# A change to a kernel

A Trainium2 kernel in raw Bass. Each change is traced through the code before it is run; then its result is given, and at the end why.

## The inputs

From the reference program:

~~~python
kernel_name = 'mk_xattn_ffn_d1_seqx_r2_861f9f'
~~~

The reference program's inputs, by name, type and shape:

~~~text
x: float32 [2, 2048, 512]
ctx_1024: float32 [2, 77, 512]
L0_xattn_Wq: float32 [512, 512]
L0_xattn_bq: float32 [512]
L0_xattn_Wk: float32 [512, 512]
L0_xattn_bk: float32 [512]
L0_xattn_Wv: float32 [512, 512]
L0_xattn_bv: float32 [512]
L0_xattn_Wo: float32 [512, 512]
L0_xattn_bo: float32 [512]
L0_ffn_w_gate: float32 [1408, 512]
L0_ffn_w_up: float32 [1408, 512]
L0_ffn_w_down: float32 [512, 1408]
~~~

## The kernel

This version passes the check below. Parts that the changes do not touch are left out, as marked.

~~~python
from contextlib import ExitStack
import concourse.bass as bass
from concourse import mybir
F32 = mybir.dt.float32
F32R = mybir.dt.float32r
BF16 = mybir.dt.bfloat16
I16 = mybir.dt.int16
ACT = mybir.ActivationFunctionType
ALU = mybir.AluOpType
AX = mybir.AxisListType
P = 128
B, SEQ, E = 2, 2048, 512
CTX = 77
HEADS, HD = 16, 32
FF = 1408
EC = E // P
FC = FF // P
T = B * SEQ // P
TB = SEQ // P
SCALE = float(HD) ** -0.5
# ... lines 21 to 28 left out
VW = HD + 1
# ... lines 30 to 35 left out
QMAX = 6.0
TINY = 1e-12
TIES_DOWN = 1.0 - 2.0 ** -23
EXP_MASK = 0x7F80
# ... lines 40 to 45 stand in the diff
def valid(t):
    return not isinstance(t, int) or 0 <= t < T
def reached(value):
    return not isinstance(value, int) or value > 0
def bcast(ap, n):
    return ap.unsqueeze(2).to_broadcast([ap.shape[0], ap.shape[1], n])
def blocks(ap):
    return ap.rearrange("p (b k) -> p b k", k=BLK)
class Quant:
    def __init__(self, ctx, nc, name, n):
        nb = n // BLK
        sb = lambda s, shape, dt=F32: ctx.enter_context(nc.sbuf_tensor(f"{name}_{s}", shape, dt))
        sem = lambda s: ctx.enter_context(nc.semaphore(f"{name}_{s}"))
        self.amax, self.scale = sb("amax", [P, nb]), sb("scale", [P, nb])
        self.inv, self.ninv = sb("inv", [P, nb]), sb("ninv", [P, nb])
        self.z, self.magic = sb("z", [P, n]), sb("magic", [P, n], BF16)
        self.amax_ready, self.scale_ready = sem("amax_ready"), sem("scale_ready")
        self.inv_ready, self.ninv_ready = sem("inv_ready"), sem("ninv_ready")
        self.z_ready, self.shifted_ready = sem("z_ready"), sem("shifted_ready")
        self.magic_ready, self.sum_ready, self.grid_ready = sem("magic_ready"), sem("sum_ready"), sem("grid_ready")
    def block_max(self, v, src):
        v.tensor_reduce(self.amax[:], blocks(src), AX.X, ALU.max, apply_absolute_value=True).then_inc(self.amax_ready, 1)
    def block_scale(self, v, done, factor=1.0 / QMAX):
        v.wait_ge(self.amax_ready, done)
        v.tensor_scalar(self.scale[:], self.amax[:], factor, TINY, ALU.mult, ALU.max).then_inc(self.scale_ready, 1)
    def invert(self, v, done):
        v.wait_ge(self.scale_ready, done)
        v.reciprocal(self.inv[:], self.scale[:]).then_inc(self.inv_ready, 1)
    def negate(self, v, done, factor=1.0):
        v.wait_ge(self.inv_ready, done)
        v.tensor_scalar(self.ninv[:], self.inv[:], factor, -TIES_DOWN, ALU.mult, ALU.mult).then_inc(self.ninv_ready, 1)
    def divide(self, v, done, src):
        v.wait_ge(self.ninv_ready, done)
        v.tensor_tensor(blocks(self.z[:]), blocks(src), bcast(self.ninv[:], BLK), ALU.mult).then_inc(self.z_ready, 1)
    def shift(self, s, done):
        s.wait_ge(self.z_ready, done)
        s.activation(self.magic[:], self.z[:], ACT.Copy, scale=ULP_SHIFT).then_inc(self.shifted_ready, 1)
    def make_magic(self, v, done):
        v.wait_ge(self.shifted_ready, done)
        v.tensor_scalar(self.magic[:].bitcast(I16), self.magic[:].bitcast(I16), EXP_MASK, HALF_BIT,
                        ALU.bitwise_and, ALU.bitwise_or).then_inc(self.magic_ready, 1)
    def add_magic(self, v, done):
        v.wait_ge(self.magic_ready, done)
        v.scalar_tensor_tensor(out=self.z[:], in0=self.magic[:], scalar=ULP_FLOOR, in1=self.z[:],
                               op0=ALU.max, op1=ALU.add).then_inc(self.sum_ready, 1)
    def take_magic(self, v, done):
        v.wait_ge(self.sum_ready, done)
        v.scalar_tensor_tensor(out=self.z[:], in0=self.magic[:], scalar=ULP_FLOOR, in1=self.z[:],
                               op0=ALU.max, op1=ALU.subtract).then_inc(self.grid_ready, 1)
    def rescale(self, v, done, out):
        v.wait_ge(self.grid_ready, done)
        return v.tensor_tensor(blocks(out), blocks(self.z[:]), bcast(self.scale[:], BLK), ALU.mult)
def split_matmuls(pe, out, pairs, rhs_slice=None):
    n = len(pairs)
    last = None
    for i, (lh, ll, rh, rl) in enumerate(pairs):
        pe.matmul(out, lh, rh, start=(i == 0), stop=False)
# ... lines 103 to 118 stand in the diff
        sem = lambda name: ctx.enter_context(nc.semaphore(name))
        TP = 3
        ident = k.ident
        ident16 = sb("ident16", [P, P], BF16)
# ... lines 123 to 125 left out
        wqh, wql = sb("wqh", [P, EC, E], F32R), sb("wql", [P, EC, E], F32R)
        bqc = sb("bqc", [P, EC])
        bkc = sb("bkc", [P, EC])
# ... lines 129 to 147 stand in the diff
            w_nat = [ssb(f"w_nat{i}", [P, EC, E]) for i in range(2)]
            wkt, wvt = ssb("wkt", [P, EC, E]), ssb("wvt", [P, EC, E])
            cin = ssb("cin", [CTX, B, E])
            ctxT = ssb("ctxT", [P, EC, B, CTX])
            brow = ssb("brow", [1, 2, E])
            bias_nat = ssb("bias_nat", [EC, 2, P])
            tp = sps("tp", [P, TP, E])
            kp = sps("kp", [P, 2, 512])
            vp = sps("vp", [P, 2, 512])
        q = sb("q", [P, E])
# ... lines 158 to 163 left out
        x1 = sb("x1", [P, 2, E])
        woh, wol = sb("woh", [P, EC, E], F32R), sb("wol", [P, EC, E], F32R)
        att = sb("att", [P, E])
        ath, atl = sb("ath", [P, EC, P], F32R), sb("atl", [P, EC, P], F32R)
        wd_out = sb("wd_out", [P, 2, 2, E], F32R)
        q_ps = ps("q_ps", [P, 512])
        s_ps = ps("s_ps", [P, S_BANKS, 512])
        o_ps = ps("o_ps", [P, 2, 512])
        w_ps = ps("w_ps", [P, 512])
        w_loaded, in_loaded = [sem(f"w_loaded{i}") for i in range(4)], sem("in_loaded")
        ident_zero, ident_ready, const_ready = sem("ident_zero"), sem("ident_ready"), sem("const_ready")
        wt_done, wth_ready, wtl_ready = sem("wt_done"), sem("wth_ready"), sem("wtl_ready")
        small_done, small_ready = sem("small_done"), sem("small_ready")
        k_done, kbd_ready = sem("k_done"), sem("kbd_ready")
        v_done, v_ready = sem("v_done"), sem("v_ready")
        bo_done, bo_ready = sem("bo_done"), sem("bo_ready")
        zeroed, pool_consts = sem("zeroed"), sem("pool_consts")
        stats_ready, mv_ready, veps_ready, rstd_ready, xn_ready = (sem(n) for n in (
            "stats_ready", "mv_ready", "veps_ready", "rstd_ready", "xn_ready"))
        xb_ready = sem("xb_ready")
        xnT_done, xnh_ready, xnl_ready = sem("xnT_done"), sem("xnh_ready"), sem("xnl_ready")
        q_done, q_copied, qT_done, q_ready = sem("q_done"), sem("q_copied"), sem("qT_done"), sem("q_ready")
        s_done, smax_ready, nsmax_ready, probs_ready = (sem(n) for n in ("s_done", "smax_ready", "nsmax_ready", "probs_ready"))
# ... lines 187 to 195 stand in the diff
        LOOPS = [(4, TB), (TB + 1, GU_PIECES - 2), (GU_PIECES, T - 2)]
        def run(eng, iteration):
            a = 0
            for lo, hi in LOOPS + [(LAST + 1, LAST + 1)]:
                for one in range(a, lo):
                    iteration(one, one + 2)
                if lo < hi:
                    with eng.Fori(lo, hi) as i:
                        iteration(i, i + 2, down=(lo >= GU_PIECES))
# ... lines 205 to 210 stand in the diff
            def load(t):
                if reached(t):
                    sp.wait_ge(x_loaded, 16 * t)
                sp.dma_start(xin[:, t % RING, :], x_t[t]).then_inc(x_loaded, 16)
            def store(t):
                sp.wait_ge(x1_ready, t + 1)
                if reached(t):
                    sp.wait_ge(x1_stored, 16 * t)
                sp.dma_start(x1_t[t], x1[:, t % 2, :]).then_inc(x1_stored, 16)
            def load_piece(n):
                if n >= 2:
                    sp.wait_ge(wquant.z_ready, n - 1)
                if n >= 1:
                    sp.wait_ge(piece_loaded, 16 * n)
                if n < GU_PIECES:
                    src = (w_gate, w_up)[n // FC].rearrange("(f p) d -> f p d", p=P)[n % FC]
                    dst = w_in[:, n % 2, :]
                else:
                    c = n - GU_PIECES
                    src = w_down.rearrange("(r p) f -> p r f", p=P)[:, :, c * P:(c + 1) * P]
# ... lines 231 to 252 left out
            load_weight(2, Wq)
            load_piece(1)
            load(1)
            load_weight(3, Wo)
            sp.wait_ge(v_ready, B)
            sp.wait_ge(zeroed, 2)
            for c in range(PV_CHUNKS):
                rows, h0, h1 = pv_chunk(c)
                for h in range(h0, h1 + 1):
                    lo, hi = max(h * CTX, c * P), min((h + 1) * CTX, c * P + rows)
                    sp.dma_start(vbd[lo - c * P:hi - c * P, :, :, c, (h - h0) * VW:(h - h0 + 1) * VW],
                                 vext[lo - h * CTX:hi - h * CTX, :, :, h, :]).then_inc(v_placed, 16)
            for t in range(2, RING):
                load(t)
            load_piece(2)
            load_piece(3)
            for t in range(T):
                if t + 4 < PIECES:
                    load_piece(t + 4)
# ... lines 272 to 281 stand in the diff
                pool.wait_ge(mv_ready, t + 1)
                if reached(t):
                    pool.wait_ge(rstd_ready, t)
                pool.tensor_tensor(veps[:], mv[:, 1:2], k.eps[:], ALU.add).then_inc(veps_ready, 1)
                pool.wait_ge(veps_ready, t + 1)
                pool.tensor_tensor(rstd[:], veps[:], k.half_neg[:], ALU.pow).then_inc(rstd_ready, 1)
                pool.wait_ge(xn_ready, t + 1)
                pool.tensor_tensor(xin[:, t % RING, :], xin[:, t % RING, :], bo_all[:], ALU.add).then_inc(xb_ready, 1)
            pool.memset(ident[:], 0.0).then_inc(ident_zero, 1)
            pool.memset(mask[:], 0.0).then_inc(ident_zero, 1)
            pool.wait_ge(ident_zero, 2)
            pool.affine_select(out=ident[:], in_=ident[:], compare_op=ALU.not_equal, fill=1.0, base=0,
# ... lines 294 to 297 left out
            pool.memset(k.half_neg[:], -0.5).then_inc(const_ready, 1)
            pool.memset(k.eps[:], LN_EPS).then_inc(pool_consts, 1)
            pool.memset(k.minus_one[:], -1.0).then_inc(pool_consts, 1)
            pool.memset(k.over_qmax[:], 1.0 / QMAX).then_inc(pool_consts, 1)
# ... lines 302 to 304 left out
            pool.wait_ge(const_ready, 4)
            pool.wait_ge(pool_consts, 3)
            pool.wait_ge(bo_ready, 1)
# ... lines 308 to 313 stand in the diff
                pe.wait_ge(w_loaded[i], 16)
                for d in range(EC):
                    n = i * EC + d
# ... lines 317 to 320 left out
                    for c in range(EC):
                        last = pe.transpose(tp[:, n % TP, c * P:(c + 1) * P], w_nat[i % 2][:, c, d * P:(d + 1) * P], ident[:])
                    last.then_inc(wt_done, 1)
            def biases():
                pe.wait_ge(ident_ready, 1)
                pe.wait_ge(in_loaded, 16 * 5)
                for b in range(B):
                    for c in range(EC):
                        pe.transpose(kp[:, b, c * P:c * P + CTX], cin[:, b, c * P:(c + 1) * P], ident[0:CTX, 0:CTX])
                for i in range(2):
                    last = pe.transpose(vp[:, 0, 8 * i:8 * i + EC], bias_nat[:, i, :], ident[0:EC, 0:EC])
                last.then_inc(small_done, 1)
                pe.wait_ge(const_ready, 4)
                pe.matmul(vp[:, 1, :], ones[:], brow[:, 1, :], start=True, stop=True).then_inc(bo_done, 1)
            def keys():
                pe.wait_ge(small_ready, 3)
                pe.wait_ge(wth_ready, EC)
                for c in range(EC):
                    for d in range(EC):
                        last = pe.matmul(kp[:, c // 2, (c % 2) * 256:(c % 2) * 256 + B * CTX],
# ... lines 341 to 362 left out
            def transpose_q(a):
                pe.wait_ge(q_copied, a + 1)
                for c in range(EC):
                    last = pe.transpose(q_ps[:, c * P:(c + 1) * P], q[:, c * P:(c + 1) * P], ident[:])
                last.then_inc(qT_done, 1)
            def transpose_piece(n):
# ... lines 369 to 371 left out
                for c in range(4):
                    last = pe.transpose(xn_ps[:, c * P:(c + 1) * P], w_q[:, c * P:(c + 1) * P], ident[:])
                last.then_inc(wT_done, 1)
            def transpose_att(t):
# ... lines 376 to 378 left out
                for c in range(EC):
                    last = pe.transpose(w_ps[:, c * P:(c + 1) * P], att[:, c * P:(c + 1) * P], ident[:])
                last.then_inc(atT_done, 1)
            def transpose_probs(t):
                pe.wait_ge(probs_ready, S_BANKS * (t + 1))
                for i in range(2 * PV_CHUNKS):
# ... lines 385 to 387 left out
                    last = pe.transpose(s_ps[0:rows, i // 4, (i % 4) * P:(i % 4 + 1) * P], probs[:, at:at + rows], ident[:])
                    if i % 4 == 3 or i == 2 * PV_CHUNKS - 1:
                        last.then_inc(pT_done, 1)
            def transpose_xn(t):
                pe.wait_ge(xn_ready, t + 1)
                pe.wait_ge(wl_ready, t + 1 if not isinstance(t, int) else min(t + 1, PIECES))
                for c in range(EC):
                    last = pe.transpose(xn_ps[:, c * P:(c + 1) * P], xn[:, c * P:(c + 1) * P], ident[:])
# ... lines 396 to 401 left out
            def scores(a):
# ... lines 403 to 409 left out
                for i, (c, h0, h1) in enumerate(S_PARTS):
# ... lines 411 to 415 left out
                    last = pe.matmul(out, qt[:, c, :], kbd[:, b, c, (h0 % 4) * CTX:(h0 % 4 + h1 - h0) * CTX],
# ... lines 417 to 419 left out
            def probs_v(t):
# ... lines 421 to 426 left out
                for half in range(2):
                    for c in range(PV_CHUNKS):
                        rows, h0, h1 = pv_chunk(c)
                        i = half * PV_CHUNKS + c
                        last = pe.matmul(o_ps[:, half, h0 * VW:(h1 + 1) * VW], probsT[0:rows, i, :],
                                         vbd[0:rows, b, half, c, 0:(h1 - h0 + 1) * VW],
                                         start=(c == 0), stop=(c == PV_CHUNKS - 1), skip_group_check=True)
                    last.then_inc(pv_done, 1)
            def iteration(a, n, down=None):
# ... lines 436 to 447 left out
                if valid(a):
                    scores(a)
                if valid(a - 1):
# ... lines 451 to 456 stand in the diff
            keys()
            iteration(-2, 0)
            values()
# ... lines 460 to 464 left out
        def _(act):
            def att_high(t):
                act.wait_ge(atT_done, t + 1)
                if reached(t):
                    act.wait_ge(wo_done, t)
                act.activation(ath[:].rearrange("p c k -> p (c k)"), w_ps[:], ACT.Copy).then_inc(ath_ready, 1)
            def q_copy(t):
                act.wait_ge(q_done, t + 1)
                if reached(t):
                    act.wait_ge(qT_done, t)
                act.activation(q[:], q_ps[:], ACT.Copy).then_inc(q_copied, 1)
# ... lines 476 to 487 left out
            def probs_copy(t):
                if reached(t):
                    act.wait_ge(pv_done, 2 * t)
                for bank in range(S_BANKS):
                    n0, n1 = 4 * bank, min(4 * bank + 4, 2 * PV_CHUNKS)
                    act.wait_ge(pT_done, S_BANKS * t + bank + 1)
                    act.activation(probsT[:, n0:n1, :].rearrange("p c k -> p (c k)"), s_ps[:, bank, 0:(n1 - n0) * P],
                                   ACT.Copy).then_inc(pT_ready, 1)
            def xn_high(t):
                act.wait_ge(xnT_done, t + 1)
                if reached(t):
                    act.wait_ge(q_done, t)
                act.activation(xnh[:].rearrange("p c k -> p (c k)"), xn_ps[:], ACT.Copy).then_inc(xnh_ready, 1)
            def exps(t):
                if reached(t):
                    act.wait_ge(pT_done, S_BANKS * t)
                for bank in range(S_BANKS):
                    act.wait_ge(nsmax_ready, S_BANKS * t + bank + 1)
                    heads = range(bank * S_HEADS, min((bank + 1) * S_HEADS, HEADS))
                    for h in heads:
                        o = (h % S_HEADS) * CTX
                        last = act.activation(probs[:, h * CTX:(h + 1) * CTX], s_ps[:, bank, o:o + CTX], ACT.Exp,
                                              bias=nsmax[:, h:h + 1], scale=SCALE)
# ... lines 511 to 516 stand in the diff
                    att_high(a - 2)
                if valid(a - 1):
# ... lines 519 to 530 stand in the diff
                    act.activation((wkt, wvt, wqh, woh)[i][:, n % EC, :], tp[:, n % TP, :], ACT.Copy).then_inc(wth_ready, 1)
            def values():
                act.wait_ge(const_ready, 4)
                for b in range(B):
                    act.wait_ge(v_done, b + 1)
                    act.activation(vext[:, b, :, :, 0:HD].rearrange("s a h d -> s (a h) d"),
                                   vp[0:CTX, b, :].rearrange("s (h d) -> s h d", d=HD),
                                   ACT.Copy).then_inc(v_ready, 1)
# ... lines 539 to 547 left out
        def _(dve):
# ... lines 549 to 591 left out
            def norm_stats(t):
                dve.wait_ge(x_loaded, 16 * (t + 1))
                dve.bn_stats(stats[:], xin[:, t % RING, :]).then_inc(stats_ready, 1)
                dve.wait_ge(stats_ready, 1)
                dve.wait_ge(stats_ready, t + 1)
                dve.bn_aggr(mv[:], stats[:]).then_inc(mv_ready, 1)
            def norm_apply(t):
                dve.wait_ge(rstd_ready, t + 1)
                if reached(t):
                    dve.wait_ge(xnT_done, t)
                dve.tensor_scalar(xn[:], xin[:, t % RING, :], mv[:, 0:1], rstd[:, 0:1],
                                  ALU.subtract, ALU.mult).then_inc(xn_ready, 1)
            def piece_quantised(n):
                if reached(n):
                    dve.wait_ge(wT_done, n)
                wquant.rescale(dve, n + 1, w_q[:]).then_inc(wq_ready, 1)
            def piece_low(n, down):
                dve.wait_ge(wh_ready, n + 1)
                if down:
                    c = n - GU_PIECES
                    high, low = (wd_out[:, c % 2, i, :].rearrange("p (c k) -> p c k", k=P) for i in range(2))
                else:
                    high, low = (w[:, :, bass.ds(n * P, P)] for w in (k.wguh, k.wgul))
                dve.tensor_tensor(low, xn_ps[:].rearrange("p (c k) -> p c k", k=P), high.bitcast(F32),
                                  ALU.subtract).then_inc(wl_ready, 1)
# ... lines 617 to 627 stand in the diff
                    wquant.negate(dve, n + 1)
                    wquant.divide(dve, n + 1, w)
                if valid(a):
                    q_bias(a)
# ... lines 632 to 655 stand in the diff
                dve.wait_ge(small_done, 1)
                dve.tensor_copy(ctxT[:].rearrange("p c b s -> p b c s"),
                                kp[:].rearrange("p b (c s) -> p b c s", s=P)[:, :, :, 0:CTX]).then_inc(small_ready, 1)
# ... lines 659 to 662 left out
            def keys():
# ... lines 664 to 666 left out
                for b in range(B):
                    for i in range(4):
                        r = slice(i * HD, (i + 1) * HD)
                        last = dve.tensor_tensor(
                            kbd[r, b, :, i * CTX:(i + 1) * CTX],
                            kp[r].rearrange("p a (c s) -> p (a c) s", c=2)[:, :, b * CTX:(b + 1) * CTX],
                            bcast(bkc[r, :], CTX), ALU.add)
                last.then_inc(kbd_ready, 1)
            def weight_low(i):
                hi, lo = ((wqh, wql), (woh, wol))[i - 2]
                for n in range(i * EC, (i + 1) * EC):
                    dve.wait_ge(wth_ready, n + 1)
                    dve.tensor_tensor(lo[:, n % EC, :], tp[:, n % TP, :], hi[:, n % EC, :].bitcast(F32),
                                      ALU.subtract).then_inc(wtl_ready, 1)
            biases()
            iteration(-2, 0)
            keys()
            iteration(-1, 1)
# ... lines 685 to 735 stand in the diff
            for a in range(LOOP_TO, LAST + 1):
                iteration(a)
# ... lines 738 to 790 stand in the diff
                split_matmuls(pe, g_ps[:, c % 2, 0:GU_N], [
                    (xqh[:, d, :], xql[:, d, :], k.wguh[:, d, cols], k.wgul[:, d, cols]) for d in range(EC)
                ]).then_inc(gate_done, 1)
            def up(t, c):
                cols = slice(FF + c * GU_N, FF + (c + 1) * GU_N)
                if reached(GU * t + c - 1):
                    pe.wait_ge(hid_ready, GU * t + c - 1)
                split_matmuls(pe, u_ps[:, c % 2, 0:GU_N], [
                    (xqh[:, d, :], xql[:, d, :], k.wguh[:, d, cols], k.wgul[:, d, cols]) for d in range(EC)
                ]).then_inc(up_done, 1)
            def transpose_hq(t, g):
                pe.wait_ge(hq_ready, t + 1)
                if reached(NG * t + g - 1):
                    pe.wait_ge(hql_ready, NG * t + g - 1)
                c0, c1 = HQ_GROUPS[g]
                for c in range(c0, c1):
                    last = pe.transpose(hq_ps[:, g % 2, c - c0, :], hidq[:, c * P:(c + 1) * P], ident[:])
                last.then_inc(hqT_done, 1)
            def down(t):
# ... lines 810 to 813 left out
                for g, (c0, c1) in enumerate(HQ_GROUPS):
                    pe.wait_ge(hqh_ready, NG * t + g + 1)
                    pe.wait_ge(hql_ready, NG * t + g + 1)
                    for c in range(c0, c1):
                        pe.matmul(d_ps[:], hqh[:, c, :], wd[:, 0, c, :], start=(c == 0), stop=False)
                        pe.matmul(d_ps[:], hqh[:, c, :], wd[:, 1, c, :], start=False, stop=False)
                        last = pe.matmul(d_ps[:], hql[:, c, :], wd[:, 0, c, :], start=False, stop=(c == FC - 1))
                last.then_inc(down_done, 1)
            def iteration(a):
# ... lines 823 to 833 left out
                    gate(a, 3)
                if valid(a - 1):
                    transpose_hq(a - 1, 1)
# ... lines 837 to 843 stand in the diff
            run(pe, iteration)
        @block.scalar
        def _(act):
            def silu_of_gate(t, c):
                act.wait_ge(gate_done, GU * t + c + 1)
                if reached(GU * t + c - 1):
                    act.wait_ge(hid_ready, GU * t + c - 1)
# ... lines 851 to 878 stand in the diff
                if valid(a - 1):
                    hq_high(a - 1, 0)
                if valid(a):
                    silu_of_gate(a, 3)
# ... lines 883 to 889 stand in the diff
        @block.vector
        def _(dve):
            def gate_times_up(t, c):
                dve.wait_ge(silu_ready, GU * t + c + 1)
# ... lines 894 to 908 stand in the diff
                dve.tensor_tensor(hql[:, c0:c1, :], hq_ps[:, g % 2, 0:c1 - c0, :], hqh[:, c0:c1, :].bitcast(F32),
                                  ALU.subtract).then_inc(hql_ready, 1)
            def add_residual(t):
# ... lines 912 to 948 stand in the diff
                    if reached(a - 1):
# ... lines 950 to 959 stand in the diff
                if valid(a - 1):
                    hq_low(a - 1, 0)
                if valid(a):
                    gate_times_up(a, 3)
# ... lines 964 to 970 stand in the diff
                    dve.wait_ge(hid_ready, GU * (a + 1))
            run(dve, iteration)
def program(nc, x, ctx_in, Wq, bq, Wk, bk, Wv, bv, Wo, bo, w_gate, w_up, w_down, out):
# ... lines 974 to 982 stand in the diff
    import numpy as _np
    import concourse.bacc as _bacc
    from concourse.bass_utils import run_bass_kernel_spmd as _run
    nc = _bacc.Bacc("TRN2", target_bir_lowering=False, num_devices=1)
    arrays, args = {}, []
    for name in _INS:
        a = _np.ascontiguousarray(inputs[name])
        arrays[f"in_{name}_dram"] = a
        args.append(nc.dram_tensor(f"in_{name}_dram", a.shape, mybir.dt.from_np(a.dtype), kind="ExternalInput").ap())
    args.append(nc.dram_tensor("out_0_dram", (B, SEQ, E), F32, kind="ExternalOutput").ap())
# ... lines 993 to 995 left out
~~~

## The check

Each version is built for the chip and then run in the instruction-level simulator with its race detector on. The run must end, and the outputs must be finite and agree with the reference within bounds. A version can fail by a data race, a semaphore race, a deadlock, NaN or inf, wrong values, a read of memory that it has not written, or a refusal by the build. The simulator fills memory that was never written with NaN and refuses most reads of bytes that still belong to an earlier tile.

## Change 1, to the kernel above

~~~diff
--- before.py
+++ after.py
@@ -40,6 +40,7 @@
 HALF_BIT = 0x0040
 ULP_SHIFT = 2.0 ** 22
 ULP_FLOOR = 1.5 * ULP_SHIFT
+RING = 5
 GU_N = 352
 GU = FF // GU_N
 HQ_GROUPS = [(0, 4), (4, 8), (8, FC)]
@@ -103,16 +104,92 @@
         pe.matmul(out, lh, rl, start=False, stop=False)
         last = pe.matmul(out, ll, rh, start=False, stop=(i == n - 1))
     return last
-class Constants:
+class Shared:
     def __init__(self, ctx, nc):
         sb = lambda name, shape, dt=F32: ctx.enter_context(nc.sbuf_tensor(name, shape, dt))
         self.ident = sb("ident", [P, P])
         self.half_neg, self.eps = sb("half_neg", [P, 1]), sb("eps", [P, 1])
         self.minus_one, self.over_qmax = sb("minus_one", [P, 1]), sb("over_qmax", [P, 1])
         self.wguh, self.wgul = sb("wguh", [P, EC, 2 * FF], F32R), sb("wgul", [P, EC, 2 * FF], F32R)
+        self.xin = sb("xin", [P, RING, E])
+        self.xn = sb("xn", [P, E])
+        self.xnh, self.xnl = sb("xnh", [P, EC, P], F32R), sb("xnl", [P, EC, P], F32R)
+        self.w_q = sb("w_q", [P, E])
+        self.quant = Quant(ctx, nc, "quant", E)
+        self.xn_ps = ctx.enter_context(nc.psum_tensor("xn_ps", [P, 512], F32))
+        self.x1_stored, self.wd_stored = ctx.enter_context(nc.semaphore("x1_stored")), ctx.enter_context(nc.semaphore("wd_stored"))
 GU_PIECES = 2 * FC
 PIECES = GU_PIECES + FC
-def attention(nc, k, x, ctx_in, Wq, bq, Wk, bk, Wv, bv, Wo, bo, w_gate, w_up, w_down, x1_dram, wd_dram):
+class FfnInput:
+    def __init__(self, ctx, nc, k):
+        sb = lambda name, shape: ctx.enter_context(nc.sbuf_tensor(name, shape, F32))
+        sem = lambda name: ctx.enter_context(nc.semaphore(name))
+        self.k, self.quant = k, k.quant
+        self.stats, self.mv = sb("f_stats", [P, 6]), sb("f_mv", [P, 2])
+        self.veps, self.rstd = sb("f_veps", [P, 1]), sb("f_rstd", [P, 1])
+        self.nmean, self.rstd_q = sb("nmean", [P, 1]), sb("rstd_q", [P, 1])
+        self.x1_loaded = sem("f_x1_loaded")
+        self.stats_ready, self.mv_ready, self.nmean_ready = sem("f_stats_ready"), sem("f_mv_ready"), sem("nmean_ready")
+        self.veps_ready, self.rstd_ready, self.rstd_q_ready = sem("f_veps_ready"), sem("f_rstd_ready"), sem("rstd_q_ready")
+        self.xc_ready, self.xq_ready = sem("xc_ready"), sem("xq_ready")
+        self.xqT_done, self.xqh_ready, self.xql_ready = sem("xqT_done"), sem("xqh_ready"), sem("xql_ready")
+    def x1(self, t):
+        return self.k.xin[:, (t + T) % RING, :]
+    def load(self, sp, t, src):
+        if reached(t):
+            sp.wait_ge(self.x1_loaded, 16 * t)
+        sp.dma_start(self.x1(t), src).then_inc(self.x1_loaded, 16)
+    def norm_stats(self, dve, t):
+        dve.wait_ge(self.x1_loaded, 16 * (t + 1))
+        dve.bn_stats(self.stats[:], self.x1(t)).then_inc(self.stats_ready, 1)
+        dve.wait_ge(self.stats_ready, 1)
+        dve.wait_ge(self.stats_ready, t + 1)
+        dve.bn_aggr(self.mv[:], self.stats[:]).then_inc(self.mv_ready, 1)
+    def scalars(self, pool, t):
+        pool.wait_ge(self.mv_ready, t + 1)
+        pool.tensor_tensor(self.nmean[:], self.mv[:, 0:1], self.k.minus_one[:], ALU.mult).then_inc(self.nmean_ready, 1)
+        pool.tensor_tensor(self.veps[:], self.mv[:, 1:2], self.k.eps[:], ALU.add).then_inc(self.veps_ready, 1)
+        pool.wait_ge(self.veps_ready, t + 1)
+        if reached(t):
+            pool.wait_ge(self.quant.ninv_ready, PIECES + t)
+        pool.tensor_tensor(self.rstd[:], self.veps[:], self.k.half_neg[:], ALU.pow).then_inc(self.rstd_ready, 1)
+        pool.wait_ge(self.rstd_ready, t + 1)
+        pool.tensor_tensor(self.rstd_q[:], self.rstd[:], self.k.over_qmax[:], ALU.mult).then_inc(self.rstd_q_ready, 1)
+    def centre(self, act, t):
+        act.wait_ge(self.nmean_ready, t + 1)
+        act.wait_ge(self.x1_loaded, 16 * (t + 1))
+        if reached(t):
+            act.wait_ge(self.quant.z_ready, PIECES + t)
+        act.activation(self.k.xn[:], self.x1(t), ACT.Identity, bias=self.nmean[:, 0:1], scale=1.0).then_inc(self.xc_ready, 1)
+    def block_max(self, dve, t):
+        dve.wait_ge(self.xc_ready, t + 1)
+        self.quant.block_max(dve, self.k.xn[:])
+    def invert(self, dve, t):
+        dve.wait_ge(self.rstd_q_ready, t + 1)
+        self.quant.block_scale(dve, PIECES + t + 1, factor=self.rstd_q[:, 0:1])
+        self.quant.invert(dve, PIECES + t + 1)
+    def divide(self, dve, t):
+        self.quant.negate(dve, PIECES + t + 1, factor=self.rstd[:, 0:1])
+        self.quant.divide(dve, PIECES + t + 1, self.k.xn[:])
+    def rescale(self, dve, t):
+        if reached(t):
+            dve.wait_ge(self.xqT_done, t)
+        self.quant.rescale(dve, PIECES + t + 1, self.k.w_q[:]).then_inc(self.xq_ready, 1)
+    def transpose(self, pe, t):
+        pe.wait_ge(self.xq_ready, t + 1)
+        if reached(t):
+            pe.wait_ge(self.xql_ready, t)
+        for c in range(EC):
+            last = pe.transpose(self.k.xn_ps[:, c * P:(c + 1) * P], self.k.w_q[:, c * P:(c + 1) * P], self.k.ident[:])
+        last.then_inc(self.xqT_done, 1)
+    def high(self, act, t):
+        act.wait_ge(self.xqT_done, t + 1)
+        act.activation(self.k.xnh[:].rearrange("p c k -> p (c k)"), self.k.xn_ps[:], ACT.Copy).then_inc(self.xqh_ready, 1)
+    def low(self, dve, t):
+        dve.wait_ge(self.xqh_ready, t + 1)
+        dve.tensor_tensor(self.k.xnl[:].rearrange("p c k -> p (c k)"), self.k.xn_ps[:],
+                          self.k.xnh[:].rearrange("p c k -> p (c k)").bitcast(F32), ALU.subtract).then_inc(self.xql_ready, 1)
+def attention(nc, k, f, x, ctx_in, Wq, bq, Wk, bk, Wv, bv, Wo, bo, w_gate, w_up, w_down, x1_dram, wd_dram):
     with ExitStack() as ctx:
         sb = lambda name, shape, dt=F32: ctx.enter_context(nc.sbuf_tensor(name, shape, dt))
         ps = lambda name, shape: ctx.enter_context(nc.psum_tensor(name, shape, F32))
@@ -129,19 +206,13 @@
         bo_all = sb("bo_all", [P, E])
         kbd = sb("kbd", [P, B, EC, 4 * CTX])
         vbd = sb("vbd", [P, B, 2, PV_CHUNKS, PV_HEADS * VW])
-        RING = 5
-        xin = sb("xin", [P, RING, E])
+        xin, xn, xnh, xnl, w_q, wquant, xn_ps = k.xin, k.xn, k.xnh, k.xnl, k.w_q, k.quant, k.xn_ps
         w_in = sb("w_in", [P, 2, E])
         x_loaded, piece_loaded, v_placed = sem("x_loaded"), sem("piece_loaded"), sem("v_placed")
         stats = sb("stats", [P, 6])
         mv = sb("mv", [P, 2])
         veps = sb("veps", [P, 1])
         rstd = sb("rstd", [P, 1])
-        xn = sb("xn", [P, E])
-        xnh, xnl = sb("xnh", [P, EC, P], F32R), sb("xnl", [P, EC, P], F32R)
-        w_q = sb("w_q", [P, E])
-        wquant = Quant(ctx, nc, "wquant", E)
-        xn_ps = ps("xn_ps", [P, 512])
         with ExitStack() as sctx:
             ssb = lambda name, shape, dt=F32: sctx.enter_context(nc.sbuf_tensor(name, shape, dt))
             sps = lambda name, shape, dt=F32: sctx.enter_context(nc.psum_tensor(name, shape, dt))
@@ -187,9 +258,9 @@
         pT_done, pT_ready = sem("pT_done"), sem("pT_ready")
         pv_done, rsum_ready, att_ready = sem("pv_done"), sem("rsum_ready"), sem("att_ready")
         atT_done, ath_ready, atl_ready = sem("atT_done"), sem("ath_ready"), sem("atl_ready")
-        wo_done, x1_ready, x1_stored = sem("wo_done"), sem("x1_ready"), sem("x1_stored")
+        wo_done, x1_ready, x1_stored = sem("wo_done"), sem("x1_ready"), k.x1_stored
         wq_ready, wT_done = sem("wq_ready"), sem("wT_done")
-        wh_ready, wl_ready, wd_stored = sem("wh_ready"), sem("wl_ready"), sem("wd_stored")
+        wh_ready, wl_ready, wd_stored = sem("wh_ready"), sem("wl_ready"), k.wd_stored
         x_t = x.rearrange("b (t p) d -> (b t) p d", p=P)
         x1_t = x1_dram.rearrange("(t p) d -> t p d", p=P)
         LAST = T + 1
@@ -205,6 +276,8 @@
                 a = hi
         def piece(n):
             return not isinstance(n, int) or 0 <= n < PIECES
+        def first_input(a, *tiles):
+            return isinstance(a, int) and a - T + 1 in (tiles or (0, 1))
         block = ctx.enter_context(nc.Block())
         @block.sync
         def _(sp):
@@ -272,10 +345,10 @@
                 store(t)
                 if t + RING < T:
                     load(t + RING)
+                else:
+                    f.load(sp, t + RING - T, x1_t[t + RING - T])
                 if GU_PIECES <= t + 3 < PIECES:
                     store_piece(t + 3)
-            sp.wait_ge(x1_stored, 16 * T)
-            sp.wait_ge(wd_stored, 16 * FC)
         @block.gpsimd
         def _(pool):
             def tile(t):
@@ -308,6 +381,8 @@
             tile(0)
             with pool.Fori(1, T) as t:
                 tile(t)
+            for t in range(2):
+                f.scalars(pool, t)
         @block.tensor
         def _(pe):
             def weight_transposed(i):
@@ -451,6 +526,9 @@
                     probs_v(a - 1)
                 if piece(n):
                     transpose_piece(n)
+                if first_input(a, 0):
+                    pe.wait_ge(wl_ready, PIECES)
+                    f.transpose(pe, 0)
             biases()
             weight_transposed(0)
             weight_transposed(1)
@@ -511,6 +589,11 @@
                     last.then_inc(probs_ready, 1)
             def iteration(a, n, down=None):
                 down = n >= GU_PIECES if isinstance(n, int) else down
+                if first_input(a, 0):
+                    act.wait_ge(xnT_done, T)
+                    f.centre(act, 0)
+                if first_input(a, 1):
+                    f.centre(act, 1)
                 if valid(a):
                     q_copy(a)
                 if valid(a - 2):
@@ -519,12 +602,17 @@
                     probs_copy(a - 1)
                 if piece(n):
                     wquant.shift(act, n + 1)
+                if first_input(a):
+                    wquant.shift(act, PIECES + a - T + 2)
                 if valid(a + 1):
                     xn_high(a + 1)
                 if valid(a):
                     exps(a)
                 if piece(n):
                     piece_high(n, down)
+                if first_input(a, 0):
+                    act.wait_ge(q_done, T)
+                    f.high(act, 0)
             def weight_high(i):
                 for n in range(i * EC, (i + 1) * EC):
                     act.wait_ge(wt_done, n + 1)
@@ -617,11 +705,17 @@
             def iteration(a, n, down=None):
                 down = n >= GU_PIECES if isinstance(n, int) else down
                 w = w_in[:, n % 2, :]
+                u = a - T + 1
                 if piece(n):
                     dve.wait_ge(piece_loaded, 16 * (n + 1))
                     wquant.block_max(dve, w)
+                if first_input(a):
+                    f.block_max(dve, u)
                 if valid(a - 2):
                     att_low(a - 2)
+                if first_input(a):
+                    f.invert(dve, u)
+                    f.divide(dve, u)
                 if piece(n):
                     wquant.block_scale(dve, n + 1)
                     wquant.invert(dve, n + 1)
@@ -632,24 +726,37 @@
                 if piece(n):
                     wquant.make_magic(dve, n + 1)
                     wquant.add_magic(dve, n + 1)
+                if first_input(a):
+                    wquant.make_magic(dve, PIECES + u + 1)
+                    wquant.add_magic(dve, PIECES + u + 1)
                 if valid(a + 1):
                     xn_low(a + 1)
                 if piece(n):
                     wquant.take_magic(dve, n + 1)
+                if first_input(a):
+                    wquant.take_magic(dve, PIECES + u + 1)
                 if valid(a - 2):
                     residual(a - 2)
                 if piece(n):
                     piece_quantised(n)
+                if first_input(a):
+                    if u == 0:
+                        dve.wait_ge(wT_done, PIECES)
+                    f.rescale(dve, u)
                 if valid(a):
                     score_max(a)
                 if valid(a + 2):
                     norm_stats(a + 2)
+                elif a - T + 2 in (0, 1):
+                    f.norm_stats(dve, a - T + 2)
                 if valid(a - 1):
                     normalise_att(a - 1)
                 if valid(a + 2):
                     norm_apply(a + 2)
                 if piece(n):
                     piece_low(n, down)
+                if first_input(a, 0):
+                    f.low(dve, 0)
             def biases():
                 dve.wait_ge(ident_ready, 1)
                 dve.tensor_copy(ident16[:], ident[:])
@@ -685,51 +792,35 @@
             weight_low(2)
             weight_low(3)
             run(dve, iteration)
-def feed_forward(nc, k, x1_dram, wd_dram, out):
+def feed_forward(nc, k, f, x1_dram, wd_dram, out):
     with ExitStack() as ctx:
         sb = lambda name, shape, dt=F32: ctx.enter_context(nc.sbuf_tensor(name, shape, dt))
         sem = lambda name: ctx.enter_context(nc.semaphore(name))
         ident = k.ident
         wd = sb("wd", [P, 2, FC, E], F32R)
-        RING = 4
-        x1 = sb("f_x1", [P, RING, E])
-        stats = sb("f_stats", [P, 6])
-        mv = sb("f_mv", [P, 2])
-        veps = sb("f_veps", [P, 1])
-        rstd = sb("f_rstd", [P, 1])
-        nmean = sb("nmean", [P, 1])
-        rstd_q = sb("rstd_q", [P, 1])
-        xc = sb("xc", [P, E])
-        xq = sb("xq", [P, E])
-        xqh, xql = sb("xqh", [P, EC, P], F32R), sb("xql", [P, EC, P], F32R)
         silu = sb("silu", [P, 2, GU_N])
         hid = sb("hid", [P, FF])
         hidq = sb("hidq", [P, FF])
         hqh, hql = sb("hqh", [P, FC, P], F32R), sb("hql", [P, FC, P], F32R)
         y = sb("y", [P, 2, E])
-        xquant = Quant(ctx, nc, "xquant", E)
         hquant = Quant(ctx, nc, "hquant", FF)
         ps = lambda name, shape: ctx.enter_context(nc.psum_tensor(name, shape, F32))
-        xq_ps = ps("xq_ps", [P, EC, P])
         g_ps = ps("g_ps", [P, 2, 512])
         u_ps = ps("u_ps", [P, 2, 512])
         hq_ps = ps("hq_ps", [P, 2, 4, P])
         d_ps = ps("d_ps", [P, E])
-        x1_loaded = sem("f_x1_loaded")
-        stats_ready, mv_ready, veps_ready, rstd_ready, rstd_q_ready, nmean_ready, xc_ready, wd_loaded = (
-            sem(n) for n in ("f_stats_ready", "f_mv_ready", "f_veps_ready", "f_rstd_ready", "rstd_q_ready",
-                             "nmean_ready", "xc_ready", "wd_loaded"))
-        xq_ready, xqT_done, xqh_ready, xql_ready = (sem(n) for n in ("xq_ready", "xqT_done", "xqh_ready", "xql_ready"))
+        wd_loaded = sem("wd_loaded")
+        xqh, xql, xquant = k.xnh, k.xnl, k.quant
         gate_done, up_done, silu_ready, hid_ready = (sem(n) for n in ("gate_done", "up_done", "silu_ready", "hid_ready"))
         hq_ready, hqT_done, hqh_ready, hql_ready = (sem(n) for n in ("hq_ready", "hqT_done", "hqh_ready", "hql_ready"))
         down_done, y_ready, y_stored = sem("down_done"), sem("y_ready"), sem("y_stored")
         x1_t = x1_dram.rearrange("(t p) d -> t p d", p=P)
         out_t = out.rearrange("b (t p) d -> (b t) p d", p=P)
         NG = len(HQ_GROUPS)
-        FIRST, LAST = -1, T + 1
+        LAST = T + 1
         LOOP_FROM, LOOP_TO = 4, T - 1
         def run(eng, iteration):
-            for a in range(FIRST, LOOP_FROM):
+            for a in range(LOOP_FROM):
                 iteration(a)
             with eng.Fori(LOOP_FROM, LOOP_TO) as a:
                 iteration(a)
@@ -738,53 +829,30 @@
         block = ctx.enter_context(nc.Block())
         @block.sync
         def _(sp):
-            def load(t):
-                if reached(t):
-                    sp.wait_ge(x1_loaded, 16 * t)
-                sp.dma_start(x1[:, t % RING, :], x1_t[t]).then_inc(x1_loaded, 16)
             def store(t):
                 sp.wait_ge(y_ready, t + 1)
                 if reached(t):
                     sp.wait_ge(y_stored, 16 * t)
                 sp.dma_start(out_t[t], y[:, t % 2, :]).then_inc(y_stored, 16)
-            load(0)
+            sp.wait_ge(k.wd_stored, 16 * FC)
             sp.dma_start(wd[:].bitcast(F32), wd_dram).then_inc(wd_loaded, 16)
-            for t in range(1, RING):
-                load(t)
+            sp.wait_ge(k.x1_stored, 16 * T)
             for t in range(T - RING):
                 store(t)
-                load(t + RING)
+                f.load(sp, t + RING, x1_t[t + RING])
             for t in range(T - RING, T):
                 store(t)
             sp.wait_ge(y_stored, 16 * T)
         @block.gpsimd
         def _(pool):
-            def tile(t):
-                pool.wait_ge(mv_ready, t + 1)
-                pool.tensor_tensor(nmean[:], mv[:, 0:1], k.minus_one[:], ALU.mult).then_inc(nmean_ready, 1)
-                pool.tensor_tensor(veps[:], mv[:, 1:2], k.eps[:], ALU.add).then_inc(veps_ready, 1)
-                pool.wait_ge(veps_ready, t + 1)
-                if reached(t):
-                    pool.wait_ge(xquant.ninv_ready, t)
-                pool.tensor_tensor(rstd[:], veps[:], k.half_neg[:], ALU.pow).then_inc(rstd_ready, 1)
-                pool.wait_ge(rstd_ready, t + 1)
-                pool.tensor_tensor(rstd_q[:], rstd[:], k.over_qmax[:], ALU.mult).then_inc(rstd_q_ready, 1)
-            tile(0)
-            with pool.Fori(1, T) as t:
-                tile(t)
+            with pool.Fori(2, T) as t:
+                f.scalars(pool, t)
         @block.tensor
         def _(pe):
-            def transpose_xq(t):
-                pe.wait_ge(xq_ready, t + 1)
-                if reached(t):
-                    pe.wait_ge(xql_ready, t)
-                for c in range(EC):
-                    last = pe.transpose(xq_ps[:, c, :], xq[:, c * P:(c + 1) * P], ident[:])
-                last.then_inc(xqT_done, 1)
             def gate(t, c):
                 if c == 0:
-                    pe.wait_ge(xqh_ready, t + 1)
-                    pe.wait_ge(xql_ready, t + 1)
+                    pe.wait_ge(f.xqh_ready, t + 1)
+                    pe.wait_ge(f.xql_ready, t + 1)
                 cols = slice(c * GU_N, (c + 1) * GU_N)
                 if reached(GU * t + c - 1):
                     pe.wait_ge(silu_ready, GU * t + c - 1)
@@ -837,7 +905,7 @@
                 if valid(a):
                     up(a, 3)
                 if valid(a + 1):
-                    transpose_xq(a + 1)
+                    f.transpose(pe, a + 1)
                 if valid(a - 1):
                     transpose_hq(a - 1, 2)
                     down(a - 1)
@@ -851,28 +919,20 @@
                 act.activation(silu[:, c % 2, :], g_ps[:, c % 2, 0:GU_N], ACT.Silu).then_inc(silu_ready, 1)
             def hq_high(t, g):
                 act.wait_ge(hqT_done, NG * t + g + 1)
-                if g == 0 and reached(t):
-                    act.wait_ge(down_done, t)
+                if g == 0:
+                    if reached(t):
+                        act.wait_ge(down_done, t)
+                    else:
+                        act.wait_ge(k.x1_stored, 16 * T)
                 c0, c1 = HQ_GROUPS[g]
                 act.activation(hqh[:, c0:c1, :], hq_ps[:, g % 2, 0:c1 - c0, :], ACT.Copy).then_inc(hqh_ready, 1)
-            def xq_high(t):
-                act.wait_ge(xqT_done, t + 1)
-                if reached(t):
-                    act.wait_ge(up_done, GU * t)
-                act.activation(xqh[:], xq_ps[:], ACT.Copy).then_inc(xqh_ready, 1)
-            def centre(t):
-                act.wait_ge(nmean_ready, t + 1)
-                act.wait_ge(x1_loaded, 16 * (t + 1))
-                if reached(t):
-                    act.wait_ge(xquant.z_ready, t)
-                act.activation(xc[:], x1[:, t % RING, :], ACT.Identity, bias=nmean[:, 0:1], scale=1.0).then_inc(xc_ready, 1)
             def iteration(a):
-                if valid(a + 1):
-                    centre(a + 1)
+                if valid(a + 1) and reached(a):
+                    f.centre(act, a + 1)
                 if valid(a - 1):
                     hquant.shift(act, a)
-                if valid(a + 1):
-                    xquant.shift(act, a + 2)
+                if valid(a + 1) and reached(a):
+                    xquant.shift(act, PIECES + a + 2)
                 if valid(a):
                     for c in range(3):
                         silu_of_gate(a, c)
@@ -883,7 +943,8 @@
                 if valid(a - 1):
                     hq_high(a - 1, 1)
                 if valid(a + 1):
-                    xq_high(a + 1)
+                    act.wait_ge(up_done, GU * (a + 1))
+                    f.high(act, a + 1)
                 if valid(a - 1):
                     hq_high(a - 1, 2)
             run(act, iteration)
@@ -894,15 +955,6 @@
                 dve.wait_ge(up_done, GU * t + c + 1)
                 dve.tensor_tensor(hid[:, c * GU_N:(c + 1) * GU_N], u_ps[:, c % 2, 0:GU_N], silu[:, c % 2, :],
                                   ALU.mult).then_inc(hid_ready, 1)
-            def norm_stats(t):
-                dve.wait_ge(x1_loaded, 16 * (t + 1))
-                dve.bn_stats(stats[:], x1[:, t % RING, :]).then_inc(stats_ready, 1)
-                dve.wait_ge(stats_ready, 1)
-                dve.wait_ge(stats_ready, t + 1)
-                dve.bn_aggr(mv[:], stats[:]).then_inc(mv_ready, 1)
-            def xq_low(t):
-                dve.wait_ge(xqh_ready, t + 1)
-                dve.tensor_tensor(xql[:], xq_ps[:], xqh[:].bitcast(F32), ALU.subtract).then_inc(xql_ready, 1)
             def hq_low(t, g):
                 dve.wait_ge(hqh_ready, NG * t + g + 1)
                 c0, c1 = HQ_GROUPS[g]
@@ -912,37 +964,33 @@
                 dve.wait_ge(down_done, t + 1)
                 if reached(t - 1):
                     dve.wait_ge(y_stored, 16 * (t - 1))
-                dve.tensor_tensor(y[:, t % 2, :], d_ps[:], x1[:, t % RING, :], ALU.add).then_inc(y_ready, 1)
+                dve.tensor_tensor(y[:, t % 2, :], d_ps[:], f.x1(t), ALU.add).then_inc(y_ready, 1)
             def iteration(a):
-                h, x = valid(a - 1), valid(a + 1)
+                h, x = valid(a - 1), valid(a + 1) and reached(a)
                 if h:
                     hquant.block_max(dve, hid[:])
                 if x:
-                    norm_stats(a + 1)
+                    f.norm_stats(dve, a + 1)
                 if h:
                     hquant.block_scale(dve, a)
                     hquant.invert(dve, a)
                     hquant.negate(dve, a)
                     hquant.divide(dve, a, hid[:])
                 if x:
-                    dve.wait_ge(xc_ready, a + 2)
-                    xquant.block_max(dve, xc[:])
-                    dve.wait_ge(rstd_q_ready, a + 2)
-                    xquant.block_scale(dve, a + 2, factor=rstd_q[:, 0:1])
-                    xquant.invert(dve, a + 2)
-                    xquant.negate(dve, a + 2, factor=rstd[:, 0:1])
-                    xquant.divide(dve, a + 2, xc[:])
+                    f.block_max(dve, a + 1)
+                    f.invert(dve, a + 1)
+                    f.divide(dve, a + 1)
                 if h:
                     hquant.make_magic(dve, a)
                     hquant.add_magic(dve, a)
                 if valid(a - 2):
                     add_residual(a - 2)
                 if x:
-                    xquant.make_magic(dve, a + 2)
+                    xquant.make_magic(dve, PIECES + a + 2)
                 if h:
                     hquant.take_magic(dve, a)
                 if x:
-                    xquant.add_magic(dve, a + 2)
+                    xquant.add_magic(dve, PIECES + a + 2)
                 if valid(a):
                     gate_times_up(a, 0)
                 if h:
@@ -950,10 +998,8 @@
                         dve.wait_ge(hqT_done, NG * (a - 1))
                     hquant.rescale(dve, a, hidq[:]).then_inc(hq_ready, 1)
                 if x:
-                    xquant.take_magic(dve, a + 2)
-                    if reached(a + 1):
-                        dve.wait_ge(xqT_done, a + 1)
-                    xquant.rescale(dve, a + 2, xq[:]).then_inc(xq_ready, 1)
+                    xquant.take_magic(dve, PIECES + a + 2)
+                    f.rescale(dve, a + 1)
                 if valid(a):
                     gate_times_up(a, 1)
                     gate_times_up(a, 2)
@@ -964,7 +1010,7 @@
                 if valid(a - 1):
                     hq_low(a - 1, 1)
                 if valid(a + 1):
-                    xq_low(a + 1)
+                    f.low(dve, a + 1)
                 if valid(a - 1):
                     hq_low(a - 1, 2)
                 if valid(a):
@@ -974,9 +1020,10 @@
     x1_dram = nc.dram_tensor("x1_dram", (B * SEQ, E), F32, kind="Internal").ap()
     wd_dram = nc.dram_tensor("wd_dram", (P, 2, FC, E), F32, kind="Internal").ap()
     with ExitStack() as ctx:
-        k = Constants(ctx, nc)
-        attention(nc, k, x, ctx_in, Wq, bq, Wk, bk, Wv, bv, Wo, bo, w_gate, w_up, w_down, x1_dram, wd_dram)
-        feed_forward(nc, k, x1_dram, wd_dram, out)
+        k = Shared(ctx, nc)
+        f = FfnInput(ctx, nc, k)
+        attention(nc, k, f, x, ctx_in, Wq, bq, Wk, bk, Wv, bv, Wo, bo, w_gate, w_up, w_down, x1_dram, wd_dram)
+        feed_forward(nc, k, f, x1_dram, wd_dram, out)
 _INS = ['x', 'ctx_1024', 'L0_xattn_Wq', 'L0_xattn_bq', 'L0_xattn_Wk', 'L0_xattn_bk', 'L0_xattn_Wv', 'L0_xattn_bv',
         'L0_xattn_Wo', 'L0_xattn_bo', 'L0_ffn_w_gate', 'L0_ffn_w_up', 'L0_ffn_w_down']
 def kernel(**inputs):
~~~

### Trace

1. Hunks in order.
- RING = 5 becomes global. `Shared` gains xin, xn, xnh/xnl, w_q, one Quant, bank xn_ps, and semaphores x1_stored and wd_stored.
- `FfnInput` is new: f_ scalars, semaphores, and methods from load to low.
- `attention` aliases the shared buffers. SP issues f.load after the last stores and drops two final waits.
- Pool runs scalars(0) and scalars(1). PE, ACT and DVE gain first_input work.
- `feed_forward` drops its own x1, xc, xq, xqh/l, xquant and xq_ps. It starts at a=0, moves the waits, and gives hq_high a wait on x1_stored.

2. Constants and loops. T=32, PIECES=33, GU_PIECES=22. `run` unrolls 0..3, loops 4..15, unrolls 16, loops 17..19, unrolls 20 and 21, loops 22..29, unrolls 30..33. `first_input` is true at integer a=31 and 32 (u=0,1). `elif a - T + 2 in (0, 1)` holds at a=30 and 31; in loops `valid` is true, so the branch is never reached. The last piece is n=32 at a=30.

3. Ring slots. x1(t) is slot (t+32)%5. At SP t=27, f.load(0) writes slot 2 = 27%5; at t=31, f.load(4) writes slot 1 = 31%5. `store(t)` has waited `x1_ready, t + 1`, which follows residual(t), the last reader of the old slot.
Can the DRAM read precede the write? store(27) waited x1_stored 16*27, so rows 0..26 have landed, and loads 0..4 read rows 0..4. Later loads follow `sp.wait_ge(k.x1_stored, 16 * T)`. Each load waits for the one before it on x1_loaded.

4. Feed-forward ring. store(t) then f.load(t+5) reuses slot (t+32)%5, whose last reader add_residual(t) is behind y_ready t+1. The final load is t+5=31.

5. Quant counts. Pieces bring each counter to 33. u=0 uses 34 and u=1 uses 35. Feed-forward a=1 handles tile 2 with PIECES+a+2=36. No gap or repeat.

6. Buffer xn. Is centre(0) over xn(31) guarded? ACT waits `xnT_done, T`, so PE has finished reading it. centre(1) waits z_ready 34, the divide of tile 0. centre(2) waits 35. Both are right.

7. Buffer w_q and bank xn_ps. f.rescale(0) waits `wT_done, PIECES` (33 pieces transposed); rescale(1) waits xqT_done 1. f.transpose(0) waits wl_ready 33, the last reader of the bank. transpose(1) runs in feed-forward a=0 and waits xq_ready 2 and xql_ready 1.

8. xnh/xnl. f.high(0) waits q_done 32, so the last q projection has read both. f.low(0) waits xqh_ready 1, which follows. For tile 1, ACT waits up_done 4 before high(1), the end of gate and up for tile 0. gate(0) finds xqh and xql at 1 from attention.

9. Pool scalars. May scalars(1) overwrite nmean while centre(0) reads it? It waits mv_ready 2; bn_aggr(1) is issued on DVE at a=31 after block_max(0) waited xc_ready 1. rstd(1) waits ninv_ready 33+1=34, the negate of u=0, and block_scale(0) was ahead of that. mv is overwritten by bn_aggr(1) only after DVE waited rstd_q_ready 1 and xc_ready 1, so both Pool reads are over. In feed-forward, tile 2 waits 35.

10. Deadlock at the tail. DVE a=30 f.norm_stats(0) needs f.load(0), after store(27), whose x1_ready 28 comes from residual(27) at a=29. At a=31 f.norm_stats(1) needs store(28), from residual(28) at a=30; store_piece(30) and load_piece(32) before it need work of a=28 only. DVE a=31 waits xc_ready 1: centre(0) opens ACT a=31 and needs nmean_ready 1 from Pool, which is past tile(31) since xn_ready 32 came at a=29. shift(34) sits in the position of a piece's shift, after probs_copy(30). f.transpose(0) ends PE a=31 and needs only the rescale, which DVE issues before score_max. f.high and f.low end their iterations. No cycle in the printed lines; 436 to 447 are left out.

11. Removed block-end waits. Attention's block may end with x1 stores in flight. Which bytes do they read, and who writes there? wd is 2*11*512*4 = 45056 bytes from attention's base. Before attention's x1 stand ident16 256, wqh/wql 16384, bqc/bkc 32, bo_all 2048, kbd 9856, vbd 7920 (5 chunks, 3 heads), w_in 4096, statistics 40, q 2048: 42680. The omitted declarations must also hold qt 2048, probs 4928, probsT 5120, smax and nsmax 128, and by their uses vext 4224 and ones: about 59700 or more. So the wd load misses x1. In feed_forward silu ends at 47872, hid at 53504, hidq at 59136, hqh at 64768, hql at 70400. x1 (4096 bytes) falls on hqh, perhaps hql. The estimate depends on unseen sizes, but the margin past hidq is about 570 bytes plus mask.

12. Guard there. The first hqh write is hq_high(0, 0), which takes the else branch and waits `k.x1_stored, 16 * T`. hql follows hqh_ready, and y follows down_done. hquant starts near 74500, well above x1. wd_out lies after woh, wol, att, ath, beyond 86000, past feed-forward's end near 84350; the wd load itself waits wd_stored 176, which covers its DRAM source. Nothing printed overlaps unordered.

13. Semaphores across the seam. x1_stored, wd_stored and the f_ ones belong to the outer stack, so they outlive attention. Every increment of x1_stored waits for the previous 16*t, so each wait has one meaning.

14. Space and legality. PSUM: setup 1+3+2+2=8 banks, main 1+1+3+2+1=8, feed-forward 1+2+2+2+1=8. SBUF in attention grows only by the six f_ tensors, 48 bytes before padding, since the rest is moved; a full total cannot be formed from the printed lines. Pool operands are all SBUF. The [P,1] factors go to the same instruction forms as before. The flattened xnh view is [P,512], matching xn_ps.

15. Feed-forward edges. a=0 skips centre, shift and x work by `reached(a)`, since tile 1 was rescaled at a=32; transpose, high and low keep `valid(a + 1)` and serve tile 1. At loop a=30 the tile is 31; a=31 does none.

16. Weighing. Ring, counters and hand-over all close. The riskiest access is the write of hqh over an x1 store still in flight, closed by `act.wait_ge(k.x1_stored, 16 * T)`; the residual doubt is that x1 starts low enough to touch hidq, and the SBUF slack. The forecast is a pass.

Verdict before the run: it passes the check (chance of passing: 82 in 100).

### Result

The version passed the check.

## Why change 1 passed

A near version failed with a data race:

~~~text
RaceCondition: Single-core race (core 0)
WRITE(hqh) without proper synchronization with prior op READ(x1) that updates x1_stored to 512, but this WRITE only waited on x1_stored >= 496. The prior op is SDMA packets on HWDGE queue of SP (qSPDynamicHW) engines 0,1,2,3,4,5,6,7,8,9,10,11,12,13,14,15 (#132 on engine 0).
Prior Instruction I-380 :  SP DMACopy wait:S[x1_stored]>=496 out=[dt.float32@x1_dram_set+2031616:[[512, 128], [1, 512]]] in=[dt.float32@x1_set+512:[[1024, 128], [1, 512]]] queue=qSPDynamicHW mode=Copy oob_is_err=True cce_op=AluOpType.bypass single_packet=False ant_dge_precooked=True  update:S[x1_stored]+=16
[cut]
~~~

From that version to this one:

~~~diff
--- before.py
+++ after.py
@@ -920,6 +920,9 @@
             def hq_high(t, g):
                 act.wait_ge(hqT_done, NG * t + g + 1)
-                if g == 0 and reached(t):
-                    act.wait_ge(down_done, t)
+                if g == 0:
+                    if reached(t):
+                        act.wait_ge(down_done, t)
+                    else:
+                        act.wait_ge(k.x1_stored, 16 * T)
                 c0, c1 = HQ_GROUPS[g]
                 act.activation(hqh[:, c0:c1, :], hq_ps[:, g % 2, 0:c1 - c0, :], ACT.Copy).then_inc(hqh_ready, 1)
~~~

The place most likely to break is the hand-over of SBUF. `attention` no longer ends with `sp.wait_ge(x1_stored, 16 * T)`, so its last x1 store can still be reading `x1` while `feed_forward` writes tensors laid over the same bytes.

The near version shows which tensor meets it. DMA I-380 stores tile 31: its DRAM offset 2031616 is 31 * 65536, and it reads `x1_set+512`, slot 31 % 2 = 1. That store raises `x1_stored` to 512, but the `hqh` write was ordered only behind 496, the value before it. The message prints no `hqh` instruction, so which of the three `hq_high` groups collided is not known.

The added branch makes ACT wait `k.x1_stored, 16 * T`, which is 512, before the first `hqh` write. Later groups follow on the same engine, and `hql` waits for `hqh_ready`. The increments are chained by `sp.wait_ge(x1_stored, 16 * t)`, so 512 means all 32 stores have landed. The deciding rule is in the message: an engine's write over bytes that a DMA reads must be ordered behind that DMA's completion, which here the wait for its full count, 512, gives. The Trainium skill's DMA page agrees that only the full increment shows completion.

The wait of SP for 512 stands after the `wd` load. Nothing that ACT waits for before its first `hqh` writes comes after it, so it does not order those writes.

On a chip. No chip run of this version is shown, and a pass in the simulator leaves that open.

The trace in hindsight. The forecast was right. Steps 11 and 12 decided it: the byte sums place `x1` past the end of `hidq` at 59136 and onto `hqh`, and the quoted wait guards the first write there. Recounting gives the same 42680, 59136 and 64768. Step 11 rested on sizes inferred for left-out declarations, with a margin of about 570 bytes. The near run names `hqh` against `x1`, and the pass settles the doubt about `hidq` and the SBUF space. Step 10 left lines 436 to 447 unread; the pass settles that no deadlock occurs in the simulator.

To carry over. When a block's closing wait on DMA stores is removed so that the next phase can start early, lay out both phases' SBUF in bytes and check that the first write over each store's source waits for the full count of the last store.
